# A change to a kernel

A Trainium2 kernel in raw Bass. Each change is traced through the code before it is run; then its result is given, and at the end why.

## The inputs

From the reference program:

~~~python
kernel_name = 'mk_cond_resid_d4_seqx_r4_4a759b'
~~~

The reference program's inputs, by name, type and shape:

~~~text
x: float32 [8, 256, 1024]
condB_thresholds: float32 [8]
condB_deltas: float32 [8]
condB_zeropoints: float32 [8]
itok_B_3_7: int32 [8]
itok_B_0_2: int32 [8]
L1_cond_weight: float32 [8, 1024, 1024]
L2_cond_W: float32 [1024, 1024]
L2_cond_lora_A: float32 [5, 1024, 32]
L2_cond_lora_B_w: float32 [1024, 32]
L3_cond_A: float32 [8, 1024, 16]
L3_cond_B: float32 [8, 16, 1024]
~~~

## The kernel

This version passes the check below. Lines that stand in the diff are not repeated here, as marked.

~~~python
import concourse.bass as bass
# ... lines 2 to 8 stand in the diff
    P = 128
    B, _, KT, T = x.shape
    OT = KT
    G = params.shape[2]
    NA = w1.shape[0]
    NL = la.shape[0]
    R2 = b2n.shape[2]
    R3 = a3.shape[0] // NA
    R = R2 + R3
    D = KT * P
    HALF = KT // 2
# ... lines 20 to 32 stand in the diff
            return ctx.enter_context(nc.sbuf_tensor(name, shape, dt))
        def pb(name):
            return ctx.enter_context(nc.psum_tensor(name, [P, 512], f32))
        def sem(name):
# ... lines 37 to 54 stand in the diff
        negtop = sb("negtop", [P, 8])
        rdelta = sb("rdelta", [P, G])
# ... lines 57 to 64 stand in the diff
        ul0 = sb("ul0", [P, D], f32r)
        va = sb("va", [P, KT, R2])
        vg = sb("vg", [P, KT, R3])
        vh = sb("vh", [P, KT, P], f32r)
        vl = sb("vl", [P, KT, P], f32r)
        lowh = sb("lowh", [P, T], f32r)
        lows = sb("lows", [P, T], f32r)
        b3s = w1b[:, OT - 1, :].rearrange("p (k r) -> p k r", k=KT)
# ... lines 73 to 85 stand in the diff
        small_in = sem("small_in")
        stage_in = [sem(f"stage_in{c}") for c in range(2)]
        u_in = sem("u_in")
# ... lines 89 to 94 stand in the diff
        mask_ready = sem("mask_ready")
        u_ready = sem("u_ready")
        clamped = sem("clamped")
# ... lines 98 to 105 stand in the diff
        vl_ready = sem("vl_ready")
        uh_ready = sem("uh_ready")
        ul_ready = sem("ul_ready")
        low_done = sem("low_done")
        lowh_ready = sem("lowh_ready")
        lows_ready = sem("lows_ready")
        d_done = sem("d_done")
        dmask_ready = sem("dmask_ready")
        g_done = sem("g_done")
        g_ready = sem("g_ready")
        e_done = sem("e_done")
        e_ready = sem("e_ready")
        w2h_ready = sem("w2h_ready")
        w2l_ready = sem("w2l_ready")
        block = ctx.enter_context(nc.Block())
        def chunk(t, c):
# ... lines 122 to 129 stand in the diff
                cut = slice(c * HALF, (c + 1) * HALF)
                sp.dma_start(xin[:, cut, :], x[bass.ds(b, 1), :, cut, :].rearrange("b p k t -> (b p) k t")) \
                    .then_inc(x_in[c], 16)
            def load_w1(a, j):
                sp.dma_start(w1b[:, 2 * j:2 * j + 2, :],
                             w1[bass.ds(a, 1), :, 2 * j:2 * j + 2, :].rearrange("a p j n -> (a p) j n")) \
                    .then_inc(w1_in[j], 16)
            def load_uv(a, lab):
                for r in (0, DUP):
                    sp.dma_start(ua[r:r + R2, :], e_dram[bass.ds(a, 1)].rearrange("a r n -> (a r) n")) \
                        .then_inc(u_in, 16)
                    sp.dma_start(ua[r + R2:r + R, :], a3[bass.ds(a * R3, R3), :]).then_inc(u_in, 16)
                sp.dma_start(va[:, :, :], la[bass.ds(lab, 1)].rearrange("a p k r -> (a p) k r")) \
                    .then_inc(v_in, 16)
                sp.dma_start(vg[:, :, :], g_dram[bass.ds(a, 1)].rearrange("a p k r -> (a p) k r")) \
                    .then_inc(v_in, 16)
            def ids_of(b):
                a = sp.value_load(ids_a[0:1, bass.ds(b, 1)], min_val=0, max_val=NA - 1)
# ... lines 148 to 169 stand in the diff
                else:
# ... lines 171 to 194 stand in the diff
                    load_x(b + 2, 0)
                sp.wait_ge(vl_ready, 4 * (b + 1))
# ... lines 197 to 203 stand in the diff
                    load_x(b + 2, 1)
            with sp.Fori(0, LAST - 1) as b:
# ... lines 206 to 231 stand in the diff
                        act.wait_ge(y_cut, 2 * b + c)
# ... lines 233 to 253 stand in the diff
                nc.scalar.activation(lowh[:, :], low_bank[:, 0:T], ACT.Copy, scale=lscale[:, 0:1]) \
# ... lines 255 to 283 stand in the diff
                if s % G:
                    dve.wait_ge(y_ready, STEPS * b + s)
                    n = MASKS * b + s - s // G
                    dve.wait_ge(clamped, n)
# ... lines 288 to 311 stand in the diff
            def cut_y(b, c):
                dve.wait_ge(y_ready, STEPS * b + G * (c + 1))
                nc.vector.scalar_tensor_tensor(ycut, absx[:, :], top[:, G - 1:G], y[:, :],
# ... lines 315 to 340 stand in the diff
                dve.wait_ge(uh_ready, b + 1)
                nc.vector.tensor_tensor(ul0[0:DUP, :], ua[0:DUP, :], uhh[0:DUP, :].bitcast(f32),
                                        ALU.subtract).then_inc(ul_ready, 1)
            def split_low(b):
                dve.wait_ge(lowh_ready, 2 * (b + 1))
                nc.vector.scalar_tensor_tensor(lows[DUP:P, :], low_bank[DUP:P, 0:T], lscale[DUP:P, 0:1],
# ... lines 347 to 355 stand in the diff
            nc.vector.tensor_scalar(ylow[:, :], par[:, 2, :], -1.0, None, ALU.mult).then_inc(par_step, 1)
            nc.vector.tensor_scalar(yhigh[:, :], par[:, 2, :], -1.0, TOP_LEVEL, ALU.mult, ALU.add) \
                .then_inc(par_step, 1)
            dve.wait_ge(par_step, 4)
# ... lines 360 to 488 stand in the diff
    import concourse.bacc as bacc
    from concourse.bass_utils import run_bass_kernel_spmd
    P = 128
    x = np.asarray(inputs["x"])
    B, T, D = x.shape
    KT = D // P
    w1 = np.asarray(inputs["L1_cond_weight"])
    w2 = np.asarray(inputs["L2_cond_W"])
    la = np.asarray(inputs["L2_cond_lora_A"])
    b2 = np.asarray(inputs["L2_cond_lora_B_w"])
    a3 = np.asarray(inputs["L3_cond_A"])
    b3 = np.asarray(inputs["L3_cond_B"])
    NA, NL, R2, R3 = w1.shape[0], la.shape[0], la.shape[2], a3.shape[2]
    params = np.stack([np.asarray(inputs[n]) for n in
                       ("condB_thresholds", "condB_deltas", "condB_zeropoints")])
    row = np.arange(P)
    arrays = {
        "x": x.reshape(B, T, KT, P).transpose(0, 3, 2, 1),
        "params": np.broadcast_to(params, (P,) + params.shape),
        "w1": w1.reshape(NA, KT, P, KT, P).transpose(0, 4, 1, 3, 2).reshape(NA, P, KT, D),
        "w2t": w2.reshape(KT, P, KT, P).transpose(0, 3, 2, 1).reshape(KT, P, D),
        "w2n": w2.reshape(KT, P, KT, P).transpose(2, 1, 0, 3).reshape(KT, P, D),
        "b3t": b3.reshape(NA * R3, KT, P).transpose(2, 1, 0),
        "b2n": b2.reshape(KT, P, R2).transpose(1, 0, 2),
        "b2r": np.tile(b2.T, (P // R2, 1)),
        "a3": a3.transpose(0, 2, 1).reshape(NA * R3, D),
        "la": la.reshape(NL, KT, P, R2).transpose(0, 2, 1, 3),
# ... lines 516 to 531 stand in the diff
~~~

## The check

Each version is built for the chip and then run in the instruction-level simulator with its race detector on. The run must end, and the outputs must be finite and agree with the reference within bounds. A version can fail by a data race, a semaphore race, a deadlock, NaN or inf, wrong values, a read of memory that it has not written, or a refusal by the build. The simulator fills memory that was never written with NaN and refuses most reads of bytes that still belong to an earlier tile.

## Change 1, to the kernel above

~~~diff
--- before.py
+++ after.py
@@ -2,7 +2,7 @@
 from concourse import mybir
 from contextlib import ExitStack
 def quantised_residual_adapter_stack(nc, x, params, w1, w2t, w2n, b3t, b2n, b2r, a3, la, ids_b, ids_a,
-                                     own_rows, low_scale, out, e_dram, g_dram):
+                                     own_rows, low_scale, ident, out, e_dram, g_dram):
     f32, f32r, bf16, i16 = mybir.dt.float32, mybir.dt.float32r, mybir.dt.bfloat16, mybir.dt.int16
     ALU = mybir.AluOpType
     ACT = mybir.ActivationFunctionType
@@ -20,13 +20,14 @@
     CH = HALF * T
     TOP_LEVEL = 63.0
     MAGIC = 1.5 * 2.0 ** 23
-    BANKS = 4
-    TILES = 2 * OT
+    PAIRS = OT // 2
+    OUT_BANKS = 2
     STEPS = 2 * G
     MASKS = STEPS - 2
     DUP = 64
     EH = NA * R2 // P
     LAST = B - 1
+    TQ, MK = 2, 4
     ctx = ExitStack()
     with ctx:
         def sb(name, shape, dt=f32):
@@ -37,18 +38,18 @@
             return ctx.enter_context(nc.semaphore(name))
         xin = sb("xin", [P, KT, T])
         x1 = sb("x1", [P, KT, T])
-        x2 = sb("x2", [P, KT, T])
+        x2 = sb("x2", [P, 2, 2 * T])
         x2h = sb("x2h", [P, KT, T], f32r)
         x2l = sb("x2l", [P, KT, T], f32r)
-        outb = sb("outb", [P, OT, T])
+        outb = sb("outb", [P, PAIRS, 2 * T])
         w1b = sb("w1b", [P, OT, KT * P])
         w2h = sb("w2h", [P, OT, KT * P], f32r)
         w2l = sb("w2l", [P, OT, KT * P], f32r)
         stage = sb("stage", [P, 2, KT * P])
         absx = sb("absx", [P, CH])
-        tq = sb("tq", [P, 2, CH])
+        tq = sb("tq", [P, TQ, CH])
         uq = sb("uq", [P, 2, CH])
-        mask = sb("mask", [P, 2, CH], bf16)
+        mask = sb("mask", [P, MK, CH], bf16)
         y = sb("y", [P, CH])
         par = sb("par", [P, 3, G])
         top = sb("top", [P, 8])
@@ -57,8 +58,10 @@
         ylow = sb("ylow", [P, G])
         yhigh = sb("yhigh", [P, G])
         magic = sb("magic", [P, 1])
+        top_spare = sb("top_spare", [P, 2])
         lscale = sb("lscale", [P, 1])
         rows = sb("rows", [P, NA])
+        eye = sb("eye", [P, P])
         dmask = sb("dmask", [P, NA, R2])
         ua = sb("ua", [P, D])
         uhh = sb("uhh", [P, D], f32r)
@@ -73,13 +76,13 @@
         b2s = w1b[:, OT - 2, 0:KT * R2].rearrange("p (k r) -> p k r", k=KT)
         ycut = uq[:, 1, :]
         gsb = ua[:, :].rearrange("p (a k r) -> p a k r", a=NA, k=KT)
-        a3s = outb[:, 0:HALF, :].rearrange("p k t -> p (k t)")
-        b2rep = outb[:, HALF:KT, :].rearrange("p k t -> p (k t)")
-        esb = x2[:, :, :].rearrange("p (h k) t -> p h (k t)", h=EH)
-        bank = [pb(f"bank{i}") for i in range(BANKS)]
+        a3s = outb[:, 0:2, :].rearrange("p j t -> p (j t)")
+        b2rep = outb[:, 2:4, :].rearrange("p j t -> p (j t)")
+        esb = x2
+        x2_bank = [pb(f"x2_bank{i}") for i in range(PAIRS)]
+        out_bank = [pb(f"out_bank{i}") for i in range(OUT_BANKS)]
         low_bank = pb("low_bank")
-        g_bank = [pb(f"g_bank{i}") for i in range(2)]
-        e_bank = pb("e_bank")
+        de_bank = pb("de_bank")
         par_in = sem("par_in")
         x_in = [sem(f"x_in{c}") for c in range(2)]
         w1_in = [sem(f"w1_in{j}") for j in range(OT // 2)]
@@ -89,6 +92,7 @@
         v_in = sem("v_in")
         store_done = [sem(f"store_done{c}") for c in range(2)]
         pads = sem("pads")
+        ua_zero = sem("ua_zero")
         par_step = sem("par_step")
         abs_ready = sem("abs_ready")
         t_ready = sem("t_ready")
@@ -98,8 +102,12 @@
         y_ready = sem("y_ready")
         y_cut = sem("y_cut")
         x1_ready = sem("x1_ready")
-        tile_done = sem("tile_done")
-        banks_free = sem("banks_free")
+        pair_done = sem("pair_done")
+        x2_ready = sem("x2_ready")
+        out_ready = sem("out_ready")
+        e_out = [sem(f"e_out{i}") for i in range(2)]
+        eye_in = sem("eye_in")
+        diag_ready = sem("diag_ready")
         x2h_ready = sem("x2h_ready")
         x2l_ready = sem("x2l_ready")
         vh_ready = sem("vh_ready")
@@ -122,8 +130,10 @@
             return t[:, c * HALF:(c + 1) * HALF, :].rearrange("p k t -> p (k t)")
         def group_of(s):
             return G - 1 - s % G
-        def tiles_read(n):
-            return BANKS + n
+        def x2_pairs(n):
+            return PAIRS + n
+        def out_pairs(n):
+            return OUT_BANKS + n
         @block.sync
         def _(sp):
             def load_x(b, c):
@@ -148,22 +158,30 @@
                 lab = sp.value_load(ids_b[0:1, bass.ds(b, 1)], min_val=0, max_val=NL - 1)
                 return a, lab
             def store(b, c):
-                cut = slice(c * HALF, (c + 1) * HALF)
-                sp.dma_start(out[bass.ds(b, 1), :, cut, :].rearrange("b p k t -> (b p) k t"),
-                             outb[:, cut, :]).then_inc(store_done[c], 16)
+                sp.dma_start(out[bass.ds(b, 1), :, 2 * c:2 * c + 2, :].rearrange("b p j t -> (b p) j t"),
+                             outb[:, 2 * c:2 * c + 2, :]).then_inc(store_done[c], 16)
             sp.dma_start(par[:, :, :], params[:, :, :]).then_inc(par_in, 16)
             load_x(0, 0)
+            for dst, src in ((b3s, b3t), (b2s, b2n), (rows[:, :], own_rows), (lscale[:, :], low_scale),
+                             (a3s, a3), (b2rep, b2r)):
+                sp.dma_start(dst, src).then_inc(small_in, 16)
             load_x(0, 1)
-            for dst, src in ((b3s, b3t), (b2s, b2n), (a3s, a3), (b2rep, b2r), (rows[:, :], own_rows),
-                             (lscale[:, :], low_scale)):
-                sp.dma_start(dst, src).then_inc(small_in, 16)
+            sp.dma_start(eye[:, :], ident[:, :]).then_inc(eye_in, 16)
             a0, lab0 = ids_of(0)
+            def store_e(e, done):
+                h, n = divmod(e, 2)
+                sp.wait_ge(e_ready, e + 1)
+                sp.dma_start(e_dram.rearrange("(h a) r n -> h (a r) n", h=EH)[h, :, n * 512:(n + 1) * 512],
+                             esb[:, e % 2, :]).then_inc(done, 16)
             for i in range(KT):
                 if i >= 2:
                     sp.wait_ge(g_done, i - 1)
                 sp.dma_start(stage[:, i % 2, :], w2n[i, :, :]).then_inc(stage_in[i % 2], 16)
-                if i % 2 == 1 and i // 2 < OT // 2 - 1:
+                if i % 2 == 1 and i // 2 < PAIRS - 1:
                     load_w1(a0, i // 2)
+                e = i - (KT - 2 * EH + 1)
+                if e >= 0:
+                    store_e(e, e_out[e % 2])
             for i in range(OT):
                 if i < 2:
                     sp.wait_ge(g_done, KT - 1 + i)
@@ -171,24 +189,25 @@
                     sp.wait_ge(w2l_ready, i - 1)
                 sp.dma_start(stage[:, i % 2, :], w2t[i, :, :]).then_inc(stage_in[i % 2], 16)
                 if i == 1:
-                    sp.wait_ge(g_ready, KT)
-                    load_w1(a0, OT // 2 - 1)
+                    sp.wait_ge(g_ready, 2)
                     sp.dma_start(g_dram.rearrange("a p k r -> p a k r"), gsb[:, :, :, :]) \
                         .then_inc(store_done[0], 16)
-                    sp.wait_ge(e_ready, 2 * EH)
-                    sp.dma_start(e_dram.rearrange("(h a) r n -> (a r) h n", h=EH), esb) \
-                        .then_inc(store_done[1], 16)
-            sp.wait_ge(store_done[0], 16)
-            sp.wait_ge(store_done[1], 16)
-            sp.wait_ge(pads, 4)
-            load_uv(a0, lab0)
-            for c in range(2):
-                sp.wait_ge(x1_ready, c + 1)
-                load_x(1, c)
+                    load_w1(a0, PAIRS - 1)
+                    store_e(2 * EH - 1, store_done[1])
+                    sp.wait_ge(store_done[0], 16)
+                    sp.wait_ge(store_done[1], 16)
+                    sp.wait_ge(e_out[0], 32)
+                    sp.wait_ge(e_out[1], 16)
+                    sp.wait_ge(ua_zero, 1)
+                    load_uv(a0, lab0)
+                    sp.wait_ge(x1_ready, 1)
+                    load_x(1, 0)
+            sp.wait_ge(x1_ready, 2)
+            load_x(1, 1)
             def next_batch(b, ahead):
                 a, lab = ids_of(b + 1)
-                for j in range(OT // 2):
-                    sp.wait_ge(tile_done, TILES * b + 2 * j + 2)
+                for j in range(PAIRS):
+                    sp.wait_ge(pair_done, 2 * PAIRS * b + j + 1)
                     load_w1(a, j)
                 if ahead:
                     sp.wait_ge(x1_ready, 2 * (b + 1) + 1)
@@ -197,7 +216,7 @@
                 sp.wait_ge(ul_ready, b + 1)
                 load_uv(a, lab)
                 for c in range(2):
-                    sp.wait_ge(banks_free, tiles_read(TILES * b + OT + (c + 1) * HALF))
+                    sp.wait_ge(out_ready, out_pairs(PAIRS * b + 2 * c + 2))
                     store(b, c)
                 if ahead:
                     sp.wait_ge(x1_ready, 2 * (b + 1) + 2)
@@ -206,26 +225,36 @@
                 next_batch(b, True)
             next_batch(LAST - 1, False)
             for c in range(2):
-                sp.wait_ge(banks_free, tiles_read(TILES * LAST + OT + (c + 1) * HALF))
+                sp.wait_ge(out_ready, out_pairs(PAIRS * LAST + 2 * c + 2))
                 store(LAST, c)
             for c in range(2):
                 sp.wait_ge(store_done[c], 16 * (B + 1))
         @block.gpsimd
         def _(pool):
+            nc.gpsimd.memset(vh[:, :, :].bitcast(f32), 0.0).then_inc(pads, 1)
+            nc.gpsimd.memset(vl[:, :, :].bitcast(f32), 0.0).then_inc(pads, 1)
+            nc.gpsimd.memset(ul0[:, :].bitcast(f32), 0.0).then_inc(pads, 1)
+            pool.wait_ge(eye_in, 16)
             for o in range(OT):
+                pool.wait_ge(stage_in[o % 2], 16 * (KT // 2 + o // 2 + 1))
+                diag = stage[:, o % 2, o * P:(o + 1) * P]
+                nc.gpsimd.tensor_tensor(diag, diag, eye[:, :], ALU.add).then_inc(diag_ready, 1)
                 pool.wait_ge(w2h_ready, o + 1)
                 nc.gpsimd.tensor_tensor(w2l[:, o, :], stage[:, o % 2, :], w2h[:, o, :].bitcast(f32),
                                         ALU.subtract).then_inc(w2l_ready, 1)
+        EARLY = 3
+        def at(early, *steps):
+            return [step - (EARLY if early else 0) for step in steps]
         @block.scalar
         def _(act):
-            def quantiser(b, s, first):
+            def quantiser(b, s, first=False):
                 c, g = s // G, group_of(s)
                 n = STEPS * b + s
                 if s % G == 0:
                     act.wait_ge(x_in[c], 16 * (b + 1))
-                if not (first and s < 2):
-                    act.wait_ge(u_ready, n - 1)
-                nc.scalar.activation(tq[:, s % 2, :], chunk(xin, c), ACT.Identity, bias=magic[:, 0:1],
+                if not (first and s < TQ):
+                    act.wait_ge(u_ready, n - TQ + 1)
+                nc.scalar.activation(tq[:, s % TQ, :], chunk(xin, c), ACT.Identity, bias=magic[:, 0:1],
                                      scale=rdelta[:, g:g + 1]).then_inc(t_ready, 1)
                 if s % G == 1:
                     if not (first and c == 0):
@@ -233,21 +262,25 @@
                     nc.scalar.activation(absx[:, :], chunk(xin, c), ACT.Abs).then_inc(abs_ready, 1)
                     act.wait_ge(abs_ready, 2 * b + c + 1)
                 if s % G:
-                    if not (first and s < 3):
-                        act.wait_ge(y_ready, n - 1)
-                    nc.scalar.activation(mask[:, s % 2, :], absx[:, :], ACT.Relu,
+                    if not (first and s < MK):
+                        act.wait_ge(y_ready, n - MK + 1)
+                    nc.scalar.activation(mask[:, s % MK, :], absx[:, :], ACT.Relu,
                                          bias=negtop[:, g:g + 1], scale=1.0).then_inc(mask_ready, 1)
-            def round_x2(b, k):
-                act.wait_ge(banks_free, tiles_read(TILES * b + k + 1))
-                nc.scalar.activation(x2h[:, k, :], x2[:, k, :], ACT.Copy).then_inc(x2h_ready, 1)
-            def round_v(b):
+            def round_x2(b, j):
+                act.wait_ge(x2_ready, x2_pairs(PAIRS * b + j + 1))
+                nc.scalar.activation(x2h[:, 2 * j:2 * j + 2, :].rearrange("p k t -> p (k t)"),
+                                     x2[:, j % 2, :], ACT.Copy).then_inc(x2h_ready, 1)
+            def round_v(b, first):
                 act.wait_ge(v_in, 32 * (b + 1))
-                act.wait_ge(banks_free, tiles_read(TILES * b))
-                for at in (0, DUP):
-                    nc.scalar.activation(vh[:, :, at:at + R2], va[:, :, :], ACT.Copy).then_inc(vh_ready, 1)
-                    nc.scalar.activation(vh[:, :, at + R2:at + R], vg[:, :, :], ACT.Copy).then_inc(vh_ready, 1)
-            def round_u(b):
+                if not first:
+                    act.wait_ge(low_done, b)
+                for c in (0, DUP):
+                    nc.scalar.activation(vh[:, :, c:c + R2], va[:, :, :], ACT.Copy).then_inc(vh_ready, 1)
+                    nc.scalar.activation(vh[:, :, c + R2:c + R], vg[:, :, :], ACT.Copy).then_inc(vh_ready, 1)
+            def round_u(b, first):
                 act.wait_ge(u_in, 64 * (b + 1))
+                if not first:
+                    act.wait_ge(pair_done, 2 * PAIRS * b)
                 nc.scalar.activation(uhh[:, :], ua[:, :], ACT.Copy).then_inc(uh_ready, 1)
             def round_low(b):
                 act.wait_ge(low_done, b + 1)
@@ -255,29 +288,50 @@
                     .then_inc(lowh_ready, 1)
                 nc.scalar.activation(lows[0:DUP, :], low_bank[0:DUP, 0:T], ACT.Copy,
                                      scale=lscale[0:DUP, 0:1]).then_inc(lowh_ready, 1)
+            def finish_out(b, j):
+                if j % 2 == 0:
+                    act.wait_ge(store_done[j // 2], 16 * (b + 1))
+                act.wait_ge(pair_done, 2 * PAIRS * b + PAIRS + j + 1)
+                nc.scalar.activation(outb[:, j, :], out_bank[j % OUT_BANKS][:, :], ACT.Copy) \
+                    .then_inc(out_ready, 1)
+            def round_w2(o):
+                act.wait_ge(diag_ready, o + 1)
+                nc.scalar.activation(w2h[:, o, :], stage[:, o % 2, :], ACT.Copy).then_inc(w2h_ready, 1)
             act.wait_ge(par_step, 7)
-            act.wait_ge(pads, 3)
             for s in range(STEPS):
                 quantiser(0, s, True)
             act.wait_ge(small_in, 96)
-            for o in range(OT):
-                act.wait_ge(stage_in[o % 2], 16 * (KT // 2 + o // 2 + 1))
-                nc.scalar.activation(w2h[:, o, :], stage[:, o % 2, :], ACT.Copy).then_inc(w2h_ready, 1)
-            def batch(b, quantise):
-                for s in range(STEPS):
-                    if s == 2:
-                        round_v(b)
-                    if s == 4:
-                        round_u(b)
-                    if 1 <= s <= KT:
-                        round_x2(b, s - 1)
-                    if s == KT + 1:
+            act.wait_ge(pads, 4)
+            round_w2(0)
+            quantiser(1, 0)
+            round_w2(1)
+            quantiser(1, 1)
+            def batch(b, steps, early=False):
+                v_at, u_at, low_at = at(early, 5, 6, 10)
+                x2_at = at(early, 6, 7, 8, 8)
+                out_at = at(early, 12, 14, 15, 17)
+                for s in range(2, STEPS + 2):
+                    if s < 2 + steps:
+                        quantiser(b + 1 + s // STEPS, s % STEPS)
+                    if early and s < OT:
+                        round_w2(s)
+                    if s == v_at:
+                        round_v(b, early)
+                    if s == u_at:
+                        round_u(b, early)
+                    for j in range(PAIRS):
+                        if s == x2_at[j]:
+                            round_x2(b, j)
+                    if s == low_at:
                         round_low(b)
-                    if quantise:
-                        quantiser(b + 1, s, False)
-            with act.Fori(0, LAST) as b:
-                batch(b, True)
-            batch(LAST, False)
+                    for j in range(PAIRS):
+                        if s == out_at[j]:
+                            finish_out(b, j)
+            batch(0, STEPS, True)
+            with act.Fori(1, LAST - 1) as b:
+                batch(b, STEPS)
+            batch(LAST - 1, STEPS - 2)
+            batch(LAST, 0)
         @block.vector
         def _(dve):
             def await_value(b, s):
@@ -288,24 +342,18 @@
                     dve.wait_ge(mask_ready, n)
             def select(s):
                 if s % G:
-                    nc.vector.copy_predicated(y[:, :], mask[:, s % 2, :].bitcast(i16), uq[:, s % 2, :]) \
+                    nc.vector.copy_predicated(y[:, :], mask[:, s % MK, :].bitcast(i16), uq[:, s % 2, :]) \
                         .then_inc(y_ready, 1)
-            def quantiser(b, s):
+            def value(b, s):
                 g = group_of(s)
-                n = STEPS * b + s
-                dve.wait_ge(t_ready, n + 1)
-                if s % G < 2:
-                    dve.wait_ge(x1_ready, 2 * b + (s - 1) // G if s else 2 * b)
-                if s:
-                    await_value(b, s - 1)
-                nc.vector.tensor_scalar(uq[:, s % 2, :], tq[:, s % 2, :], -MAGIC, par[:, 1, g:g + 1],
+                if s % G == 1:
+                    dve.wait_ge(x1_ready, 2 * b + s // G)
+                dve.wait_ge(t_ready, STEPS * b + s + 1)
+                nc.vector.tensor_scalar(uq[:, s % 2, :], tq[:, s % TQ, :], -MAGIC, par[:, 1, g:g + 1],
                                         ALU.add, ALU.mult).then_inc(u_ready, 1)
-                if s:
-                    select(s - 1)
-                if s == G:
-                    cut_y(b, 0)
-                    dve.wait_ge(y_cut, 2 * b + 1)
-                dve.wait_ge(u_ready, n + 1)
+            def clamp(b, s):
+                g = group_of(s)
+                dve.wait_ge(u_ready, STEPS * b + s + 1)
                 clamped_y = uq[:, s % 2, :] if s % G else y[:, :]
                 nc.vector.tensor_scalar(clamped_y, uq[:, s % 2, :], ylow[:, g:g + 1], yhigh[:, g:g + 1],
                                         ALU.max, ALU.min).then_inc(clamped if s % G else y_ready, 1)
@@ -315,26 +363,44 @@
                                                ALU.is_gt, ALU.mult).then_inc(y_cut, 1)
             def add_y(b, c):
                 dve.wait_ge(y_cut, 2 * b + c + 1)
-                nc.vector.tensor_tensor(chunk(x1, c), chunk(xin, c), ycut, ALU.add) \
-                    .then_inc(x1_ready, 1)
-            def finish_x2(b, k):
-                dve.wait_ge(tile_done, TILES * b + k + 1)
-                nc.vector.tensor_tensor(x2[:, k, :], bank[k % BANKS][:, 0:T], x1[:, k, :], ALU.add) \
-                    .then_inc(banks_free, 1)
-            def split_x2(b, k):
-                dve.wait_ge(x2h_ready, KT * b + k + 1)
-                nc.vector.tensor_tensor(x2l[:, k, :], x2[:, k, :], x2h[:, k, :].bitcast(f32), ALU.subtract) \
-                    .then_inc(x2l_ready, 1)
-            def finish_out(b, o):
-                if o % HALF == 0:
-                    dve.wait_ge(store_done[o // HALF], 16 * (b + 1))
-                dve.wait_ge(tile_done, TILES * b + OT + o + 1)
-                nc.vector.tensor_tensor(outb[:, o, :], bank[o % BANKS][:, 0:T], x2[:, o, :], ALU.add) \
-                    .then_inc(banks_free, 1)
+                nc.vector.tensor_tensor(chunk(x1, c), chunk(xin, c), ycut, ALU.add).then_inc(x1_ready, 1)
+            def quantiser(b, s, first=False, meanwhile=None):
+                before = None if first and s == 0 else (b, s - 1) if s else (b - 1, STEPS - 1)
+                if before:
+                    await_value(*before)
+                value(b, s)
+                if meanwhile:
+                    meanwhile()
+                if before:
+                    select(before[1])
+                    if s % G == 0:
+                        chunk_before = (before[0], before[1] // G)
+                        cut_y(*chunk_before)
+                        add_y(*chunk_before)
+                        dve.wait_ge(y_cut, 2 * chunk_before[0] + chunk_before[1] + 1)
+                clamp(b, s)
+            def flush(b):
+                await_value(b, STEPS - 1)
+                select(STEPS - 1)
+                cut_y(b, 1)
+                add_y(b, 1)
+            def finish_x2(b, j):
+                dve.wait_ge(pair_done, 2 * PAIRS * b + j + 1)
+                if j >= 2:
+                    dve.wait_ge(x2l_ready, PAIRS * b + j - 1)
+                nc.vector.tensor_tensor(x2[:, j % 2, :], x2_bank[j][:, :],
+                                        x1[:, 2 * j:2 * j + 2, :].rearrange("p k t -> p (k t)"), ALU.add) \
+                    .then_inc(x2_ready, 1)
+            def split_x2(b, j):
+                dve.wait_ge(x2h_ready, PAIRS * b + j + 1)
+                pair = slice(2 * j, 2 * j + 2)
+                nc.vector.tensor_tensor(x2l[:, pair, :].rearrange("p k t -> p (k t)"), x2[:, j % 2, :],
+                                        x2h[:, pair, :].rearrange("p k t -> p (k t)").bitcast(f32),
+                                        ALU.subtract).then_inc(x2l_ready, 1)
             def split_v(b):
                 dve.wait_ge(vh_ready, 4 * (b + 1))
-                for at in (0, DUP):
-                    for src, lo, hi in ((va, at, at + R2), (vg, at + R2, at + R)):
+                for c in (0, DUP):
+                    for src, lo, hi in ((va, c, c + R2), (vg, c + R2, c + R)):
                         nc.vector.tensor_tensor(vl[:, :, lo:hi], src[:, :, :], vh[:, :, lo:hi].bitcast(f32),
                                                 ALU.subtract).then_inc(vl_ready, 1)
             def split_u(b):
@@ -347,9 +413,6 @@
                                                lowh[DUP:P, :].bitcast(f32), ALU.mult, ALU.subtract) \
                     .then_inc(lows_ready, 1)
             nc.vector.memset(magic[:, :], MAGIC).then_inc(pads, 1)
-            nc.vector.memset(vh[:, :, :].bitcast(f32), 0.0).then_inc(pads, 1)
-            nc.vector.memset(vl[:, :, :].bitcast(f32), 0.0).then_inc(pads, 1)
-            nc.vector.memset(ul0[:, :].bitcast(f32), 0.0).then_inc(banks_free, BANKS)
             dve.wait_ge(par_in, 16)
             nc.vector.max(top[:, :], par[:, 0, :]).then_inc(par_step, 1)
             nc.vector.reciprocal(rdelta[:, :], par[:, 1, :]).then_inc(par_step, 1)
@@ -360,129 +423,153 @@
             nc.vector.tensor_scalar(negtop[:, :], top[:, :], -1.0, None, ALU.mult).then_inc(par_step, 1)
             nc.vector.tensor_tensor(ylow[:, :], ylow[:, :], par[:, 1, :], ALU.mult).then_inc(par_step, 1)
             nc.vector.tensor_tensor(yhigh[:, :], yhigh[:, :], par[:, 1, :], ALU.mult).then_inc(par_step, 1)
+            nc.vector.memset(top_spare[:, 0:1], 0.0).then_inc(x2_ready, PAIRS)
+            nc.vector.memset(top_spare[:, 1:2], 0.0).then_inc(out_ready, OUT_BANKS)
             dve.wait_ge(par_step, 7)
             def adapters_part(s):
-                if s == 1:
+                if s == 4:
                     dve.wait_ge(d_done, 1)
                     for a in range(NA):
-                        nc.vector.tensor_scalar(dmask[:, a, :], e_bank[:, 0:R2], rows[:, a:a + 1], None,
+                        nc.vector.tensor_scalar(dmask[:, a, :], de_bank[:, 0:R2], rows[:, a:a + 1], None,
                                                 ALU.mult).then_inc(dmask_ready, 1)
-                if 2 <= s < 2 + KT:
-                    i = s - 2
-                    dve.wait_ge(g_done, i + 1)
-                    nc.vector.tensor_tensor(gsb[:, :, i, :],
-                                            g_bank[i % 2][:, 0:NA * R3].rearrange("p (a r) -> p a r", a=NA),
-                                            b3s[:, i, :].rearrange("p (a r) -> p a r", a=NA), ALU.add) \
-                        .then_inc(g_ready, 1)
-                if 2 + KT <= s < 2 + KT + 2 * EH:
-                    h, n = divmod(s - 2 - KT, 2)
-                    cut = slice(n * 512, (n + 1) * 512)
-                    dve.wait_ge(e_done, 2 * h + n + 1)
-                    nc.vector.tensor_tensor(esb[:, h, cut], e_bank[:, :], b2rep[:, cut], ALU.add) \
+                if s in (11, 14):
+                    h = (s - 11) // 3
+                    tiles = slice(h * HALF, (h + 1) * HALF)
+                    dve.wait_ge(g_done, HALF * (h + 1))
+                    for i in range(h * HALF, (h + 1) * HALF):
+                        done = nc.vector.tensor_tensor(
+                            gsb[:, :, i, :],
+                            out_bank[h][:, (i % HALF) * P:(i % HALF + 1) * P].rearrange("p (a r) -> p a r", a=NA),
+                            b3s[:, i, :].rearrange("p (a r) -> p a r", a=NA), ALU.add)
+                    done.then_inc(g_ready, 1)
+                if 6 <= s < 6 + 2 * EH:
+                    e = s - 6
+                    dve.wait_ge(e_done, e + 1)
+                    if e >= 2:
+                        dve.wait_ge(e_out[e % 2], 16)
+                    nc.vector.tensor_tensor(esb[:, e % 2, :], de_bank[:, :],
+                                            b2rep[:, (e % 2) * 512:(e % 2 + 1) * 512], ALU.add) \
                         .then_inc(e_ready, 1)
             for s in range(STEPS):
-                quantiser(0, s)
+                quantiser(0, s, True)
                 adapters_part(s)
-                if s == G:
-                    add_y(0, 0)
-            await_value(0, STEPS - 1)
-            select(STEPS - 1)
-            cut_y(0, 1)
-            add_y(0, 1)
-            for c in range(2):
-                dve.wait_ge(store_done[c], 16)
-            nc.vector.memset(ua[:, :], 0.0).then_inc(pads, 1)
-            def batch(b, quantise):
-                for s in range(STEPS):
-                    if 1 <= s <= KT:
-                        finish_x2(b, s - 1)
-                    if s == KT:
-                        split_x2(b, KT - 1)
-                    if s == 3:
+            quantiser(1, 0)
+            dve.wait_ge(store_done[0], 16)
+            nc.vector.memset(ua[:, :], 0.0).then_inc(ua_zero, 1)
+            def batch(b, steps, early=False):
+                v_at, u_at, low_at = at(early, 4, 5, 10)
+                finish_at = at(early, 5, 6, 7, 8)
+                for s in range(1, STEPS + 1):
+                    if s == v_at:
                         split_v(b)
-                    if s == 5:
+                    if s == u_at:
                         split_u(b)
-                    if s == KT + 1:
+                    if s == low_at:
                         split_low(b)
-                    if KT < s < STEPS - 1:
-                        finish_out(b, s - KT - 1)
-                    if quantise:
-                        quantiser(b + 1, s)
-                    if quantise and s == KT:
-                        add_y(b + 1, 0)
-                    if 1 <= s < KT:
-                        split_x2(b, s - 1)
-                if quantise:
-                    await_value(b + 1, STEPS - 1)
-                finish_out(b, OT - 2)
-                if quantise:
-                    select(STEPS - 1)
-                    cut_y(b + 1, 1)
-                    add_y(b + 1, 1)
-                finish_out(b, OT - 1)
-            with dve.Fori(0, LAST) as b:
-                batch(b, True)
-            batch(LAST, False)
+                    for j in range(PAIRS):
+                        if s == finish_at[j]:
+                            finish_x2(b, j)
+                    urgent = (lambda: split_x2(b, PAIRS - 1)) if s == finish_at[-1] else None
+                    if s < 1 + steps:
+                        quantiser(b + 1 + s // STEPS, s % STEPS, meanwhile=urgent)
+                    elif urgent:
+                        urgent()
+                    for j in range(PAIRS - 1):
+                        if s == finish_at[j]:
+                            split_x2(b, j)
+            batch(0, STEPS, True)
+            with dve.Fori(1, LAST - 1) as b:
+                batch(b, STEPS)
+            batch(LAST - 1, STEPS - 1)
+            flush(LAST)
+            batch(LAST, 0)
         @block.tensor
         def _(pe):
             pe.wait_ge(small_in, 96)
             for k in range(KT):
-                last = nc.tensor.matmul(e_bank[:, 0:R2], b3s[:, k, :], b2s[:, k, :],
+                last = nc.tensor.matmul(de_bank[:, 0:R2], b3s[:, k, :], b2s[:, k, :],
                                         start=(k == 0), stop=(k == KT - 1))
             last.then_inc(d_done, 1)
+            def adapters_e(e):
+                per = P // R2
+                h, n = divmod(e, 2)
+                if e:
+                    pe.wait_ge(e_ready, e)
+                else:
+                    pe.wait_ge(dmask_ready, NA)
+                nc.tensor.matmul(de_bank[:, :], dmask[:, h * per:(h + 1) * per, :].rearrange("p a r -> p (a r)"),
+                                 a3s[:, n * 512:(n + 1) * 512], start=True, stop=True).then_inc(e_done, 1)
             for i in range(KT):
                 pe.wait_ge(stage_in[i % 2], 16 * (i // 2 + 1))
-                if i >= 2:
-                    pe.wait_ge(g_ready, i - 1)
                 for o in range(OT):
-                    last = nc.tensor.matmul(g_bank[i % 2][:, 0:NA * R3], stage[:, i % 2, o * P:(o + 1) * P],
-                                            b3s[:, o, :], start=(o == 0), stop=(o == OT - 1))
+                    last = nc.tensor.matmul(out_bank[i // HALF][:, (i % HALF) * P:(i % HALF + 1) * P],
+                                            stage[:, i % 2, o * P:(o + 1) * P], b3s[:, o, :],
+                                            start=(o == 0), stop=(o == OT - 1))
                 last.then_inc(g_done, 1)
-            pe.wait_ge(dmask_ready, NA)
-            for h in range(EH):
-                for n in range(2):
-                    if 2 * h + n:
-                        pe.wait_ge(e_ready, 2 * h + n)
-                    per = P // R2
-                    nc.tensor.matmul(e_bank[:, :], dmask[:, h * per:(h + 1) * per, :].rearrange("p a r -> p (a r)"),
-                                     a3s[:, n * 512:(n + 1) * 512], start=True, stop=True).then_inc(e_done, 1)
-            def free_bank(b, s):
-                pe.wait_ge(banks_free, TILES * b + s + 1)
-                return bank[s % BANKS][:, 0:T]
-            def batch(b):
-                for o in range(OT):
-                    if o % 2 == 0:
-                        pe.wait_ge(w1_in[o // 2], 16 * (b + 1))
-                    into = free_bank(b, o)
-                    for k in range(KT):
-                        if o == 0 and k % HALF == 0:
-                            pe.wait_ge(x1_ready, 2 * b + k // HALF + 1)
-                        last = nc.tensor.matmul(into, w1b[:, o, k * P:(k + 1) * P], x1[:, k, :],
-                                                start=(k == 0), stop=(k == KT - 1))
-                    last.then_inc(tile_done, 1)
-                pe.wait_ge(vl_ready, 4 * (b + 1))
-                for k in range(KT):
-                    pe.wait_ge(x2l_ready, KT * b + k + 1)
+                e = i - HALF + 1
+                if 0 <= e < 2 * EH:
+                    adapters_e(e)
+            def product(b, o, tiles):
+                into = out_bank[o // 2 % OUT_BANKS][:, (o % 2) * T:(o % 2 + 1) * T]
+                for k in tiles:
+                    cut = slice(k * P, (k + 1) * P)
+                    for i, (w, xs) in enumerate(((w2h, x2h), (w2l, x2h), (w2h, x2l))):
+                        nc.tensor.matmul(into, w[:, o, cut], xs[:, k, :], start=(o % 2 == 0 and k == 0 and i == 0),
+                                         stop=False, skip_group_check=True)
+            def v_x2(tiles):
+                for k in tiles:
                     for i, (v, xs) in enumerate(((vh, x2h), (vl, x2h), (vh, x2l))):
                         last = nc.tensor.matmul(low_bank[:, 0:T], v[:, k, :], xs[:, k, :],
-                                                start=(k == 0 and i == 0), stop=(k == KT - 1 and i == 2))
-                last.then_inc(low_done, 1)
-                for o in range(OT):
-                    into = free_bank(b, OT + o)
+                                                start=(k == 0 and i == 0), stop=(k == KT - 1 and i == 2),
+                                                skip_group_check=True)
+                return last
+            def batch(b, w2_comes=False):
+                for c in range(2):
+                    pe.wait_ge(x1_ready, 2 * b + c + 1)
+                    for o in range(OT):
+                        j = o // 2
+                        if c == 0 and o % 2 == 0:
+                            pe.wait_ge(w1_in[j], 16 * (b + 1))
+                            pe.wait_ge(x2_ready, PAIRS * b + j + 1)
+                        for k in range(c * HALF, (c + 1) * HALF):
+                            last = nc.tensor.matmul(x2_bank[j][:, (o % 2) * T:(o % 2 + 1) * T],
+                                                    w1b[:, o, k * P:(k + 1) * P], x1[:, k, :],
+                                                    start=(o % 2 == 0 and k == 0), stop=(k == KT - 1),
+                                                    skip_group_check=True)
+                        if c == 1 and o % 2 == 1:
+                            last.then_inc(pair_done, 1)
+                early, late = range(KT - 2), range(KT - 2, KT)
+                pe.wait_ge(vl_ready, 4 * (b + 1))
+                pe.wait_ge(x2l_ready, PAIRS * (b + 1) - 1)
+                v_x2(early)
+                pe.wait_ge(out_ready, PAIRS * b + 1)
+                if w2_comes:
+                    pe.wait_ge(w2l_ready, 1)
+                product(b, 0, early)
+                pe.wait_ge(x2l_ready, PAIRS * (b + 1))
+                v_x2(late).then_inc(low_done, 1)
+                product(b, 0, late)
+                for o in range(1, OT):
                     if o % 2 == 0:
-                        pe.wait_ge(w2l_ready, o + 2)
-                    for k in range(KT):
-                        cut = slice(k * P, (k + 1) * P)
-                        for i, (w, xs) in enumerate(((w2h, x2h), (w2l, x2h), (w2h, x2l))):
-                            nc.tensor.matmul(into, w[:, o, cut], xs[:, k, :], start=(k == 0 and i == 0),
-                                             stop=False)
-                    if o == 0:
-                        pe.wait_ge(lows_ready, b + 1)
-                        pe.wait_ge(ul_ready, b + 1)
-                    cut = slice(o * P, (o + 1) * P)
-                    nc.tensor.matmul(into, uhh[:, cut], lows[:, :], start=False, stop=False)
-                    nc.tensor.matmul(into, ul0[:, cut], lows[:, :], start=False, stop=True).then_inc(tile_done, 1)
-            with pe.Fori(0, B) as b:
+                        pe.wait_ge(out_ready, PAIRS * b + o // 2 + 1)
+                    if w2_comes:
+                        pe.wait_ge(w2l_ready, o + 1)
+                    product(b, o, range(KT))
+                    if o % 2 == 1:
+                        if o == 1:
+                            pe.wait_ge(lows_ready, b + 1)
+                            pe.wait_ge(ul_ready, b + 1)
+                        for q in (o - 1, o):
+                            into = out_bank[o // 2 % OUT_BANKS][:, (q % 2) * T:(q % 2 + 1) * T]
+                            cut = slice(q * P, (q + 1) * P)
+                            nc.tensor.matmul(into, uhh[:, cut], lows[:, :], start=False, stop=False,
+                                             skip_group_check=True)
+                            last = nc.tensor.matmul(into, ul0[:, cut], lows[:, :], start=False, stop=True,
+                                                    skip_group_check=True)
+                        last.then_inc(pair_done, 1)
+            pe.wait_ge(g_ready, 2)
+            batch(0, True)
+            with pe.Fori(1, B) as b:
                 batch(b)
 def kernel(**inputs):
     import numpy as np
@@ -516,16 +603,17 @@
         "ids_b": np.asarray(inputs["itok_B_0_2"]).reshape(1, B),
         "ids_a": np.asarray(inputs["itok_B_3_7"]).reshape(1, B),
         "own_rows": (row[:, None] // R3 == np.arange(NA)).astype(np.float32),
+        "ident": np.eye(P, dtype=np.float32),
         "low_scale": np.where(row % 64 < R2, 0.5, 1.0).astype(np.float32)[:, None],
     }
     arrays = {n: np.ascontiguousarray(a) for n, a in arrays.items()}
     nc = bacc.Bacc("TRN2", target_bir_lowering=False, num_devices=1)
     args = {n: nc.dram_tensor(n, a.shape, mybir.dt.from_np(a.dtype), kind="ExternalInput").ap()
             for n, a in arrays.items()}
-    args["out"] = nc.dram_tensor("out", (B, P, KT, T), mybir.dt.float32, kind="ExternalOutput").ap()
+    args["out"] = nc.dram_tensor("out", (B, P, KT // 2, 2 * T), mybir.dt.float32, kind="ExternalOutput").ap()
     args["e_dram"] = nc.dram_tensor("e_dram", (NA, R2, D), mybir.dt.float32, kind="Internal").ap()
     args["g_dram"] = nc.dram_tensor("g_dram", (NA, P, KT, R3), mybir.dt.float32, kind="Internal").ap()
     quantised_residual_adapter_stack(nc, **args)
     r = run_bass_kernel_spmd(nc, [arrays], core_ids=[0])
-    got = np.asarray(r.results[0]["out"])
+    got = np.asarray(r.results[0]["out"]).reshape(B, P, KT, T)
     return np.ascontiguousarray(got.transpose(0, 3, 2, 1).reshape(B, T, D))
~~~

### Trace

**Step 1. The hunks, in order.**
- Signature: new input `ident`.
- Constants: `BANKS`/`TILES` become `PAIRS`, `OUT_BANKS = 2`, `TQ = 2`, `MK = 4`.
- Buffers: `x2` and `outb` become pair-shaped, `mask` has four slots, and `eye` and `top_spare` are new.
- Aliases and PSUM: `a3s`, `b2rep` and `esb` re-cut; `x2_bank` x4, `out_bank` x2, `low_bank`, `de_bank`.
- Semaphores: `ua_zero`, `pair_done`, `x2_ready`, `out_ready`, `e_out[2]`, `eye_in`, `diag_ready`.
- SP: stores by pair, `store_e` spread over the `w2n` loop, and `load_uv` and `load_x(1, 0)` moved into trip `i == 1` of the `w2t` loop.
- Pool: three memsets, then the identity added to the diagonal of `stage`.
- ACT: `finish_out` arrives, `w2` rounding is interleaved, and `quantiser(1, 0)` and `quantiser(1, 1)` run ahead of batch 0.
- DVE: `quantiser` split into `value`/`clamp`; `quantiser(1, 0)` runs before the `ua` memset, which now increments `ua_zero`.
- PE: pairs per bank, split contraction, adapter products interleaved.
- Host: `ident`, and a reshaped `out`.

**Step 2. Shapes and space.** `top` holds 8 values and is indexed at `G - 1`, while `adapters_part` reaches s = 14 inside `range(STEPS)`, so G = 8 and STEPS = 16. `esb[:, e % 2, :]` takes 512 columns, so T = 256. `store_e` with `e_out[0] >= 32` and `e_out[1] >= 16` means EH = 2, with KT = OT = 8, PAIRS = 4 and CH = 1024. PSUM needs 4 + 2 + 1 + 1 = 8 banks of 2 KiB, exactly the memory.

For SBUF, the changed lines give `x2` 8192 to 4096 bytes, `mask` 4096 to 8192, `eye` +512 and `top_spare` +8. The growth is 520 bytes per partition. Large tensors: `xin`, `x1`, `x2h`, `x2l`, `outb`, `stage`, `tq`, `uq`, `mask` at 8192 each make 73728; `x2`, `absx`, `y` 12288; three weight buffers 98304; `ua`, `uhh`, `ul0` 12288; `vh`, `vl` 8192; `lowh`, `lows` 2048. That is 206848. With NA = 8, R2 = 32, R3 = 16 as the widest plausible split, `va` 1024, `vg` 512, `dmask` 1024 and `eye` 512 bring 209920, against about 212992 usable. The remaining tensors are a few tens of bytes each. No overflow shows.

**Step 3. Does the spread of `store_e` stall?** SP trip i = 5 loads after `g_done >= 4`, then waits `e_ready >= 1`. PE runs `adapters_e(0)` after its trip i = 3, following `dmask_ready`, which DVE sends at s = 4. DVE adds at s = 6, so `store_e(0)` goes out. At s = 8 DVE needs `e_done >= 3` and `e_out[0] >= 16`. PE reaches e = 2 after trip i = 5, whose stage load preceded `store_e(0)`. For e = 3, `store_e(1)` in SP trip 6 fills `e_out[1]`, and PE waits `e_ready >= 3`. `store_e(2)` in trip 7 is placed after the trip 7 load. No cycle here.

**Step 4. Is `esb = x2` overwritten under a store?** `finish_x2(0, 0)` writes slot 0, which `store_e(2)` reads. In the early batch, `split_v` stands at 4 - 3 = 1 and `finish_x2` at 2. `split_v` needs `vh_ready`, which needs `v_in >= 32`, which needs `load_uv`, issued after `sp.wait_ge(e_out[0], 32)` and `sp.wait_ge(store_done[1], 16)`. Those two waits protect both slots.

**Step 5. Last part of the adapter store.** SP trip `i == 1` waits `g_ready >= 2`. DVE increments at s = 11 and s = 14, after `g_done` 4 and 8. Only the last of four DVE adds increments; VectorE is a strict FIFO in the Trainium skill's PSUM page, and a next op held by the pipeline flush starts after the former one, so the count covers the four. `load_w1(a0, 3)` overwrites `b3s`/`b2s` after their last readers. Then SP issues `store_e(3)` and waits both `store_done` counts and `e_out`; all can be met by DVE steps up to s = 14.

**Step 6. Who raises `ua_zero`, and what stands before it?** SP now continues in this order:
`sp.wait_ge(ua_zero, 1)`, `load_uv(a0, lab0)`, `sp.wait_ge(x1_ready, 1)`, `load_x(1, 0)`.

DVE runs `quantiser(0, s, True)` for 16 steps, then `quantiser(1, 0)`, then `dve.wait_ge(store_done[0], 16)`, and only then `nc.vector.memset(ua[:, :], 0.0).then_inc(ua_zero, 1)`. The question is whether `quantiser(1, 0)` can finish before SP passes its wait.

Inside it, `value(1, 0)` executes `dve.wait_ge(t_ready, STEPS * b + s + 1)`, which is 16 + 0 + 1 = 17. ACT gives one `t_ready` increment per `quantiser` call. The loop `quantiser(0, s, True)` gives 16. The seventeenth comes from ACT's `quantiser(1, 0)`, after `round_w2(0)`.

**Step 7. What does ACT's `quantiser(1, 0)` need?** With s = 0, `s % G == 0` holds, so it executes `act.wait_ge(x_in[c], 16 * (b + 1))`, which is `x_in[0] >= 32`. No `first` flag guards that wait. `x_in[0]` gets 16 from `load_x(0, 0)`. The only other increments come from `load_x(1, 0)` and from the `load_x(b + 2, 0)` calls in `next_batch`, later still on the same queue.

The circle is therefore: SP waits `ua_zero >= 1` before `load_x(1, 0)`; DVE sends `ua_zero` only after `t_ready >= 17`; ACT sends the seventeenth `t_ready` only after `x_in[0] >= 32`; that needs `load_x(1, 0)`. Every increment has one source, so no schedule opens it.

**Step 8. Can ACT or DVE get around it?** Each engine's block is one in-order stream, and these waits are on the streams themselves. `round_w2(0)` before ACT's call is satisfiable: Pool's `diag_ready` needs `eye_in` and `stage_in[0] >= 80`, the latter from SP trip i = 0. So ACT does arrive at `x_in[0]` and stays there.

**Step 9. Could another fault be met before the stall?** `magic` is read by ACT after `par_step >= 7`, which later DVE instructions raise; FIFO order covers the memset. `ident` is loaded before Pool's `eye_in` wait. The diagonal add has all operands in SBUF, and its `diag_ready`/`w2h_ready` chain orders the in-place update before the subtract. The G products put four groups in one bank, each with start: each finishes before the next begins, and start clears bits, not data. Nothing earlier fails on the printed lines.

**Step 10. Forecast.** The certain fault is the three-engine wait circle in the prologue: SP at `ua_zero`, DVE at `t_ready` 17, ACT at `x_in[0]` 32. It is met on every schedule before batch 0 can load its adapters, and the forecast is a hang.

Verdict before the run: it deadlocks (chance of passing: 3 in 100).

### Result

The version deadlocked.

~~~text
DeadlockException: Deadlock detected!
simulate(): machine quiescent with 56 timeline(s) still parked — deadlock:
  core 0 I-1099: parked on SemWait { wait: SyncWait { sync_type: semaphore, id: 118, ant_name: Some("t_ready"), wait_mode: sem_ge_imm, wait_value: Some(17), wait_reg: None }, receive_overhead_ns: 7 }
  core 0 I-1850: parked on SemWait { wait: SyncWait { sync_type: semaphore, id: 124, ant_name: Some("x1_ready"), wait_mode: sem_ge_imm, wait_value: Some(2), wait_reg: None }, receive_overhead_ns: 29 }
[cut]
~~~

## Trying a fix

Step 7 found it: the `t_ready` 17 wait is DVE's in `quantiser(1, 0)`; `x1_ready` 2 likely is PE's, its victim. The rest is cut. `x_in[0]` must reach 32 before `ua_zero`; moving SP's `load_x(1, 0)` keeps the early quantiser.

~~~diff
--- before.py
+++ after.py
@@ -199,8 +199,8 @@
                     sp.wait_ge(e_out[0], 32)
                     sp.wait_ge(e_out[1], 16)
+                    sp.wait_ge(x1_ready, 1)
+                    load_x(1, 0)
                     sp.wait_ge(ua_zero, 1)
                     load_uv(a0, lab0)
-                    sp.wait_ge(x1_ready, 1)
-                    load_x(1, 0)
             sp.wait_ge(x1_ready, 2)
             load_x(1, 1)
~~~

DVE raises `x1_ready` to 1 at s = 8, after the last reads of `xin` chunk 0, so the load goes out safely without `ua_zero`. ACT then sends the seventeenth `t_ready`, DVE clears `ua`, and `load_uv` follows. `load_x(1, 1)` needs `w2l_ready` 6, which Pool raises after `round_w2(5)` in ACT's early batch, which stands before its step 8. No count or space changes. The remaining risk is a hidden race or wrong value in the main body, which this run never reached. Chance of passing: 83 in 100.

The patched version passed the check.

The run confirms that the reordered loads open the prologue's wait circle and shows no second fault; the patched version was not run on a chip. The patch cures the fault: it reorders two existing pairs of SP lines, adds no wait and keeps the early quantiser. Only `load_uv` goes later on the queue. Moving the DVE memset ahead of `quantiser(1, 0)` would also open the circle (not run), but would put that step behind `dve.wait_ge(store_done[0], 16)`. "which this run never reached" is too broad: the wait that the cause gives to PE stands inside `batch(0, True)`.

## Why change 1 failed

Each stream executes its waits in order, and a signal whose sender is waiting for something queued behind that same signal cannot arrive; the rule comes from the code. Before the change, DVE cleared `ua` before any batch-1 quantiser step, so SP's wait for the memset did not depend on `load_x(1, 0)`. A chip would hang too (not run): the Trainium skill's page Debugging Trainium Hangs lists an unsatisfiable set of semaphore waits as a cause.

The trace in hindsight. Steps 6 and 7 decided the case, and the runs bear them out: the reordered loads alone let the version pass. The trace did not list the parked PE wait, a consequence of the circle. Step 5 lets the last of four adds stand for all four, which rests on completion order; those lines remain in the patched version, and the check reported no race there. The trace named no second fault, and none showed.

To carry over. When work is moved ahead of a signal in an engine's stream, as the next batch's first step was here, follow each wait in that work back through its senders and check that none of them is queued behind a wait for that same signal.
